# A change to a kernel

A Trainium2 kernel in raw Bass. Each change is traced through the code before it is run; then its result is given, and at the end why.

## The inputs

From the reference program:

~~~python
kernel_name = 'mk_prb_d4_jaxref_r8_f64f32'
~~~

The reference program's inputs, by name, type and shape:

~~~text
L0_attn_x: float32 [8, 512, 128]
L0_attn_Wqkv: float32 [128, 384]
L0_attn_Wproj: float32 [128, 128]
L0_attn_bproj: float32 [128]
L0_attn_q_scale: float32 [8]
L0_attn_k_scale: float32 [8]
L0_ffn_gate_w: float32 [10, 128]
L0_ffn_gate_b: float32 [10]
L0_ffn_expert_w: float32 [8, 128, 128]
L0_ffn_expert_b: float32 [8, 128]
L1_attn_Wq: float32 [64, 128]
L1_attn_bq: float32 [64]
L1_attn_Wk: float32 [64, 128]
L1_attn_bk: float32 [64]
L1_attn_Wv: float32 [64, 128]
L1_attn_bv: float32 [64]
L1_attn_decay: float32 [64]
L1_attn_Wo: float32 [128, 64]
L1_attn_bo: float32 [128]
L1_ffn_gate_w: float32 [8, 128]
L1_ffn_w1: float32 [8, 128, 128]
L1_ffn_w2: float32 [8, 128, 128]
L2_attn_Wq: float32 [512, 128]
L2_attn_Wk: float32 [512, 128]
L2_attn_Wv: float32 [1024, 128]
L2_ffn_w1_w: float32 [512, 128]
L2_ffn_w1_s: float32 [512]
L2_ffn_w2_w: float32 [512, 128]
L2_ffn_w2_s: float32 [512]
L2_ffn_h1_w: float32 [512, 512]
L2_ffn_h1_s: float32 [512]
L2_ffn_h2_w: float32 [512, 512]
L2_ffn_h2_s: float32 [512]
L2_ffn_w3_w: float32 [128, 512]
L2_ffn_w3_s: float32 [128]
L3_attn_xw: float32 [128]
L3_attn_rW: float32 [128, 128]
L3_attn_kW: float32 [128, 128]
L3_attn_vW: float32 [128, 128]
L3_attn_gW: float32 [128, 128]
L3_attn_r_la: float32 [64, 128]
L3_attn_r_lb: float32 [128, 64]
L3_attn_r_ll: float32 [128]
L3_attn_k_la: float32 [64, 128]
L3_attn_k_lb: float32 [128, 64]
L3_attn_k_ll: float32 [128]
L3_attn_v_la: float32 [64, 128]
L3_attn_v_lb: float32 [128, 64]
L3_attn_v_ll: float32 [128]
L3_attn_g_la: float32 [64, 128]
L3_attn_g_lb: float32 [128, 64]
L3_attn_g_ll: float32 [128]
L3_attn_d_la: float32 [64, 128]
L3_attn_d_lb: float32 [128, 64]
L3_attn_d_ll: float32 [128]
L3_attn_ln_w: float32 [8]
L3_attn_ln_b: float32 [8]
L3_attn_oW: float32 [128, 128]
L3_attn_init_state: float32 [16, 8, 8]
L3_attn_u: float32 [128]
L3_ffn_W1: float32 [512, 128]
L3_ffn_b1: float32 [512]
L3_ffn_W2: float32 [128, 512]
L3_ffn_b2: float32 [128]
~~~

## The kernel

This version passes the check below. Parts that the changes do not touch are left out, as marked.

~~~python
from contextlib import ExitStack
import numpy as np
import concourse.bass as bass
from concourse import mybir
F32 = mybir.dt.float32
BF16 = mybir.dt.bfloat16
ALU = mybir.AluOpType
ACT = mybir.ActivationFunctionType
AX_X = mybir.AxisListType.X
B, T, D = 8, 512, 128
NTOK = B * T
P = 128
NBLK = T // P
NT = NTOK // P
EPS = 1e-5
H0, HD0 = 16, 8
E0, E0_TRUE = 10, 8
# ... lines 18 to 71 left out
def packed(v):
# ... lines 73 to 76 left out
    first = {
# ... lines 78 to 137 left out
    return [common, first, second, third, third_whole, fourth]
# ... lines 139 to 152 left out
def layer_norm(nc, ctx, sh, xc, ps, x_loaded=None):
# ... lines 154 to 157 left out
    def ahead(eng, n, first, second, between=None):
        for b in range(n):
            first(b)
        if between:
            between(eng)
        with eng.Fori(0, B - n) as b:
            first(b + n)
# ... lines 165 to 167 left out
    def tensor(pe):
        def mean(b):
# ... lines 170 to 179 left out
        ahead(pe, 3, mean, variance, between)
# ... lines 181 to 183 left out
            nc.vector.tensor_tensor(xc[:, at(b)], x[:, at(b)], ps[:, b, :], ALU.subtract).then_inc(centred, 1)
        def scale(b):
            dve.wait_ge(rstd_done, b + 1)
            nc.vector.tensor_tensor(xn[:, at(b)], xc[:, at(b)], xn[:, at(b)], ALU.mult).then_inc(normed, 1)
        ahead(dve, 4, centre, scale)
    def scalar(act):
        def square(b):
            act.wait_ge(centred, b + 1)
            nc.scalar.activation(xn[:, at(b)], xc[:, at(b)], ACT.Square).then_inc(squared, 1)
        def rstd(b):
            act.wait_ge(var_done, b + 1)
            nc.scalar.activation(xn[:, at(b)], ps[:, b, :], ACT.Ln, bias=sh["eps"][:, 0:1])
            act.drain()
            nc.scalar.activation(xn[:, at(b)], xn[:, at(b)], ACT.Exp, scale=-0.5).then_inc(rstd_done, 1)
        act.wait_ge(sh["eps_set"], 2)
        ahead(act, 2, square, rstd)
    return tensor, vector, scalar, normed
def gate_logits(nc, xn, gate, ps, n, tiles):
    for t in tiles:
        last = nc.tensor.matmul(ps[:, t * n:(t + 1) * n], xn[:, t * P:(t + 1) * P], gate, start=True, stop=True)
    return last
def over(a, n):
    return a.unsqueeze(2).broadcast_to([a.shape[0], a.shape[1], n])
def probabilities(nc, dve, lg, stat, exped_in, exped, n):
    nc.vector.reduce_max(stat[:, 0:NT], lg[:, :, :], AX_X)
    dve.drain()
    nc.vector.tensor_tensor(lg[:, :, :], lg[:, :, :], over(stat[:, 0:NT], n), ALU.subtract).then_inc(exped_in, 1)
    dve.wait_ge(exped, 1)
    nc.vector.reduce_sum(stat[:, 0:NT], lg[:, :, :], AX_X)
    dve.drain()
    nc.vector.reciprocal(stat[:, NT:2 * NT], stat[:, 0:NT])
    dve.drain()
    nc.vector.tensor_tensor(lg[:, :, :], lg[:, :, :], over(stat[:, NT:2 * NT], n), ALU.mult)
    dve.drain()
def precedence(nc, dve, p, first, n):
    for e in range(n):
        for others, before in ((slice(0, e), ALU.is_ge), (slice(e, n), ALU.is_gt)):
            count = others.stop - others.start
            if count:
                nc.vector.tensor_tensor(first[:, :, e, others], p[:, :, others], over(p[:, :, e], count), before)
    dve.drain()
AHEAD1 = 5
VARIANCES_AHEAD1 = 3
SCALED_AHEAD1 = 1
def slot0(use):
    return ring_order0().index(use) % RING0
def centre_bank1(b):
    first, second, last = (2 * slot0(("centre1", n)) for n in range(3))
    return [first, first + 1, second, last, last + 1, BANK_Y0, first, first + 1][b]
def variance_bank1(b):
    return BANK_O0 if b % 2 else 2 * slot0(("centre1", 1)) + 1
SETS = H0
LAG = 2
# ... lines 237 to 247 stand in the diff
            if s in (0, 1):
                order.append(("rep", b, 2 + s))
            if s == 2 and b + 1 < B:
                order.append(("qk", b + 1))
            if s == 3 and b > 0:
                order.append(("nd", b - 1))
            if s == 5 and b + 1 < B:
                order.append(("v", b + 1))
            if s == 7 and b + 1 < B:
                order.append(("ms", b + 1))
            if s in (14, 15) and b + 1 < B:
                order.append(("rep", b + 1, s - 14))
    return order + [("nd", B - 1)] + [("centre1", n) for n in range(3)]
def layer0_mix(nc, sh):
    x, xn, w = sh["x"], sh["xn"], sh["w"][0]
    turn_of = {use: n for n, use in enumerate(ring_order0())}
    with ExitStack() as ctx:
        sb = lambda name, shape, dt=F32: ctx.enter_context(nc.sbuf_tensor(name, shape, dt))
        sem = lambda name: ctx.enter_context(nc.semaphore(name))
        stacks = {"q": [sb(f"q_stack{i}", [P, 4, T]) for i in range(2)],
                  "k": [sb(f"k_stack{i}", [P, 4, T]) for i in range(2)]}
        sel = sb("sel", [P, 4, P])
        v = [sb(f"v{i}", [P, NBLK, H0, 32]) for i in range(2)]
        probs = [sb(f"probs0_{i}", [P, 4, T]) for i in range(3)]
        qk, sq, inv = sb("qk", [P, 2, T]), sb("sq", [P, 2, T]), sb("inv", [P, 2, T])
        high, low = sb("qk_high", [P, 2, T]), sb("qk_low", [P, 2, T])
        o_sb = sb("o_sb", [P, 4, T])
        nd, rden, on = sb("nd", [P, 2, T]), sb("rden", [P, T]), sb("on", [P, T])
        cwb = sb("cwb", [P, E0_TRUE, T])
        cwT = sb("cwT", [E0_TRUE, T])
        xe = sb("xe", [P, 3, T])
        lg, rank = sh["logits0"], sb("rank0", [P, NT, E0])
        first = cwb[:, :, :].rearrange("p e t -> p (e t)")[:, 0:NT * E0 * E0].rearrange("p (t e f) -> p t e f", t=NT, e=E0)
        stat, cw, cw_rows = sb("stat0", [P, 3 * NT]), sb("cw0", [P, NT, E0_TRUE]), sb("cw_rows0", [P, 2, P])
        bound = sb("bound", [P, 12])
        ps_ring = sh["ps01"][:, 0:2 * RING0, :].rearrange("p (r k) t -> p r k t", k=2)
        ps_o, ps_y = (sh["ps01"][:, n, :] for n in (BANK_O0, BANK_Y0))
        ring_done = [sem(f"ring0_done{i}") for i in range(RING0)]
        ring_read = [sem(f"ring0_read{i}") for i in range(RING0)]
        padded = sem("padded")
        sel_ready = sem("sel_ready")
        bound_ready = sem("bound_ready")
        squared, inv_ready = sem("squared"), sem("inv_ready")
        scaled = sem("scaled")
        split_ready = sem("split_ready")
        pv_done = sem("pv_done")
        o_copied, on_ready = sem("o_copied"), sem("on_ready")
        xe_ready, xe_used = sem("xe_ready"), sem("xe_used")
        y_done, x_added = sem("y_done"), sem("x_added")
        cw_loaded, biased = sem("cw_loaded"), sem("biased")
        route_pe, route_dve, exp_out, cw_stored = (sem(n) for n in ("route_pe", "route_dve", "exp_out", "cw_stored"))
        LOGITS, TURNED = 1, 2
        EXP_IN, COMBINED, ROWS = 1, 2, 3
# ... lines 301 to 304 left out
        taken_order = ("first s0", "first r0", "first s1", "first r1", "first s2", "first r2", "first s3", "first s4", "first r3", "first r4",
# ... lines 306 to 327 left out
        def _(sp):
# ... lines 329 to 333 left out
            sp.wait_ge(route_dve, ROWS)
            to = sh["cw_dram"].rearrange("e (k t p) -> k t e p", k=2, p=P)
            for k in range(2):
                sp.dma_start(to[k], cw_rows[:, k, :]).then_inc(cw_stored, 16)
            sp.wait_ge(cw_stored, 32)
            for b in range(B):
                if b:
                    sp.wait_ge(xe_ready, b * E0_TRUE)
                    sp.wait_ge(biased, b)
                here = sh["cw_dram"][:, at(b)]
                sp.dma_start(cwb[:, :, :], here.unsqueeze(0).broadcast_to([P, E0_TRUE, T])).then_inc(cw_loaded, 16)
                sp.dma_start(cwT[:, :], here).then_inc(cw_loaded, 16)
        @block.gpsimd
        def _(pool):
            for i in range(2):
                nc.gpsimd.memset(v[i][:, :, :, 9:32], 0.0).then_inc(padded, 1)
                nc.gpsimd.memset(v[i][:, :, :, 8:9], 1.0).then_inc(padded, 1)
            for b in range(B):
                was_read(pool, ("qk", b))
                nc.gpsimd.tensor_tensor(sq[:, :, :], qk[:, :, :], qk[:, :, :], ALU.mult).then_inc(squared, 1)
        @block.scalar
        def _(act):
            nc.scalar.preload_act_table_set("natural_log_exp_and_others")
            def first_rms(n):
                ps, read = filled(act, ("ms", 0))
                half = inv[:, n, :]
                taken = nc.scalar.activation(half, ps[:, n, :], ACT.Ln, bias=bound[:, 8:9])
                if n == 1:
                    taken.then_inc(read, 1)
                act.drain()
                nc.scalar.activation(half, half, ACT.Exp, scale=0.5)
                act.drain()
                nc.scalar.activation(half, half, ACT.Ln, bias=bound[:, 9:10])
                act.drain()
                nc.scalar.activation(half, half, ACT.Exp, scale=-1.0).then_inc(inv_ready, 1)
            def rms(b, step):
                if step == 0:
                    ps, read = filled(act, ("ms", b))
                    act.wait_ge(scaled, b)
                    nc.scalar.activation(inv[:, :, :], ps, ACT.Ln, bias=bound[:, 8:9]).then_inc(read, 1)
                elif step == 1:
                    nc.scalar.activation(inv[:, :, :], inv[:, :, :], ACT.Exp, scale=0.5)
                elif step == 2:
                    nc.scalar.activation(inv[:, :, :], inv[:, :, :], ACT.Ln, bias=bound[:, 9:10])
                else:
                    nc.scalar.activation(inv[:, :, :], inv[:, :, :], ACT.Exp, scale=-1.0).then_inc(inv_ready, 2)
                act.drain()
            def first_square(g):
                act.wait_ge(norm0_dve, norm0_order.index(f"c{g}") + 1)
                nc.scalar.activation(of_group(xn, g), centred_group(g), ACT.Square).then_inc(norm_taken, 1)
            def first_root(g):
                ps, read = filled(act, ("var", g))
                root = of_group(xn, g)
                nc.scalar.activation(root, ps[:, 0:len(GROUPS0[g]), :], ACT.Ln, bias=sh["eps"][:, 0:1]).then_inc(read, 1)
                act.drain()
                nc.scalar.activation(root, root, ACT.Exp, scale=-0.5).then_inc(norm_taken, 1)
            act.wait_ge(sh["eps_set"], 2)
# ... lines 391 to 400 stand in the diff
            for b in range(B):
                for s in range(SETS):
                    n = b * SETS + s
                    if n >= 3:
                        act.wait_ge(pv_done, n - 2)
                    if n == 1:
                        act.wait_ge(norm0_dve, len(norm0_order))
                    if n == ROUTED_AT:
                        act.wait_ge(route_dve, EXP_IN)
                        nc.scalar.activation(lg[:, :, :], lg[:, :, :], ACT.Exp).then_inc(exp_out, 1)
                    for half in range(2):
                        ps, read = filled(act, ("s", b, s, half))
                        nc.scalar.activation(probs[n % 3][:, 2 * half:2 * half + 2, :], ps, ACT.Exp,
                                             scale=float(HD0) ** -0.5).then_inc(read, 1)
                    if b + 1 < B and 7 <= s < 11:
                        rms(b + 1, s - 7)
            def square1(b):
                act.wait_ge(norm1_done, done_order.index(f"c{b}") + 1)
                nc.scalar.activation(xn[:, at(b)], bank1(centre_bank1(b)), ACT.Square).then_inc(norm_taken, 1)
            def rstd1(b):
                act.wait_ge(norm1_done, done_order.index(f"v{b}") + 1)
                nc.scalar.activation(xn[:, at(b)], bank1(variance_bank1(b)), ACT.Ln, bias=sh["eps"][:, 0:1]).then_inc(norm_taken, 1)
                act.drain()
                nc.scalar.activation(xn[:, at(b)], xn[:, at(b)], ACT.Exp, scale=-0.5).then_inc(norm_taken, 1)
            square1(0)
            for b in range(1, AHEAD1):
                square1(b)
                if b <= VARIANCES_AHEAD1:
                    rstd1(b - 1)
        @block.vector
        def _(dve):
            def bounds():
                nc.vector.tensor_tensor(bound[:, 0:8], w["qs_row"], w["ks_row"], ALU.mult)
                dve.drain()
                nc.vector.scalar_tensor_tensor(bound[:, 0:8], bound[:, 0:8], -1.0, bound[:, 0:8], ALU.mult, ALU.max)
                dve.drain()
                nc.vector.reduce_max(bound[:, 8:9], bound[:, 0:8], AX_X)
                dve.drain()
                nc.vector.tensor_scalar(bound[:, 11:12], w["shift_row"], bound[:, 8:9], -BOUND0, ALU.mult, ALU.mult)
                nc.vector.tensor_copy(bound[:, 10:11], w["shift_row"])
                dve.drain()
                nc.vector.memset(bound[:, 8:9], 2.0 ** -63)
                nc.vector.memset(bound[:, 9:10], 1e-8).then_inc(bound_ready, 1)
            def take_qk(b):
                ps, read = filled(dve, ("qk", b))
                nc.vector.tensor_copy(qk[:, :, :], ps).then_inc(read, 1)
            def take_v(b):
                ps, read = filled(dve, ("v", b))
                if b > 1:
                    dve.wait_ge(pv_done, (b - 1) * SETS)
                nc.vector.tensor_copy(v[b % 2][:, :, :, 0:8], ps[:, 0, :].rearrange("p (m h c) -> p m h c", m=NBLK, c=8)
                                      ).then_inc(read, 1)
            def first_scale_qk(n, scale):
# ... lines 454 to 470 left out
            def take_rep(b, i):
                name, n = ("q", "k")[i % 2], i // 2
                ps, read = filled(dve, ("rep", b, i))
                nc.vector.tensor_scalar(single(stacks[name][b % 2][:, 2 * n:2 * n + 2, :]), ps,
                                        bound[:, 10 + i % 2:11 + i % 2], None, ALU.add).then_inc(read, 1)
            def copy_o(b, g):
                dve.wait_ge(pv_done, b * SETS + 4 * g + 4)
                if b:
                    filled(dve, ("nd", b - 1))
                nc.vector.tensor_copy(o_sb[:, g, :], ps_o[:, :]).then_inc(o_copied, 1)
            def weigh(b, e):
                n = b * E0_TRUE + e
                if e == 0:
                    dve.wait_ge(cw_loaded, b * 32 + 32)
                if n >= 3:
                    dve.wait_ge(xe_used, n - 2)
                nc.vector.tensor_tensor(xe[:, n % 3, :], xn[:, at(b)], cwb[:, e, :], ALU.mult).then_inc(xe_ready, 1)
# ... lines 488 to 497 left out
                nc.vector.tensor_tensor(on[:, part], nd[:, 0, part], rden[:, part], ALU.mult).then_inc(on_ready, 1)
            def add(b):
                dve.wait_ge(y_done, b + 1)
                nc.vector.scalar_tensor_tensor(x[:, at(b)], ps_y[:, :], w["bproj0"], x[:, at(b)],
                                               ALU.add, ALU.add).then_inc(x_added, 1)
            def route_start():
                dve.wait_ge(route_pe, LOGITS)
                nc.vector.tensor_tensor(lg[:, :, :], ps_y[:, 0:NT * E0].rearrange("p (t e) -> p t e", e=E0),
                                        w["gate0_b"].unsqueeze(1).broadcast_to([P, NT, E0]), ALU.add)
                dve.drain()
                nc.vector.reduce_max(stat[:, 0:NT], lg[:, :, :], AX_X)
                dve.drain()
                nc.vector.tensor_tensor(lg[:, :, :], lg[:, :, :], over(stat[:, 0:NT], E0), ALU.subtract).then_inc(route_dve, 1)
            def route_probs():
                dve.wait_ge(exp_out, 1)
                nc.vector.reduce_sum(stat[:, 0:NT], lg[:, :, :], AX_X)
                dve.drain()
                nc.vector.reciprocal(stat[:, NT:2 * NT], stat[:, 0:NT])
                dve.drain()
                nc.vector.tensor_tensor(lg[:, :, :], lg[:, :, :], over(stat[:, NT:2 * NT], E0), ALU.mult)
                dve.drain()
            def route():
                nc.vector.reduce_sum(rank[:, :, :], first[:, :, :, :], AX_X)
                dve.drain()
                nc.vector.tensor_scalar(rank[:, :, :], rank[:, :, :], 1.5, None, ALU.is_lt)
                dve.drain()
                nc.vector.tensor_tensor(cw[:, :, :], lg[:, :, 0:E0_TRUE], rank[:, :, 0:E0_TRUE], ALU.mult)
                dve.drain()
                nc.vector.reduce_sum(stat[:, 0:NT], cw[:, :, :], AX_X)
                dve.drain()
                nc.vector.tensor_scalar(stat[:, NT:2 * NT], stat[:, 0:NT], 0.0, None, ALU.is_le)
                dve.drain()
                nc.vector.tensor_tensor(stat[:, 0:NT], stat[:, 0:NT], stat[:, NT:2 * NT], ALU.add)
                dve.drain()
                nc.vector.reciprocal(stat[:, 2 * NT:3 * NT], stat[:, 0:NT])
                dve.drain()
                nc.vector.tensor_tensor(cw[:, :, :], cw[:, :, :], over(stat[:, 2 * NT:3 * NT], E0_TRUE),
                                        ALU.mult).then_inc(route_dve, 1)
            def store_rows():
                dve.wait_ge(route_pe, TURNED)
                nc.vector.tensor_copy(cw_rows[:, :, :], ps_y[:, 0:2 * P].rearrange("p (k c) -> p k c", k=2)).then_inc(route_dve, 1)
            def first_centre(g):
                ps, read = filled(dve, ("mean", g))
                nc.vector.tensor_tensor(centred_group(g), of_group(x, g), ps[:, 0:len(GROUPS0[g]), :], ALU.subtract).then_inc(read, 1)
                dve.drain()
                dve.sem_inc(norm0_dve, 1)
            def first_scale(g):
                dve.wait_ge(norm_taken, taken_order.index(f"first r{g}") + 1)
                nc.vector.tensor_tensor(of_group(xn, g), centred_group(g), of_group(xn, g), ALU.mult).then_inc(norm0_dve, 1)
            nc.vector.memset(sh["eps"][:, 0:1], EPS).then_inc(sh["eps_set"], 1)
            nc.vector.memset(sh["eps"][:, 1:2], 1.0).then_inc(sh["eps_set"], 1)
            first_centre(0)
            first_centre(1)
            first_scale(0)
# ... lines 552 to 559 stand in the diff
            nc.vector.tensor_copy(single(sel[:, :, :]), w["select"].rearrange("p (s c) -> p s c", c=P)).then_inc(sel_ready, 1)
            first_centre(4)
            first_scale_qk(0, "qs_col")
            first_scale_qk(1, "ks_col")
            take_rep(0, 0)
            take_rep(0, 1)
            first_scale(3)
# ... lines 567 to 590 stand in the diff
                    weigh(b, 1)
                    add(b - 1)
                    weigh(b, 2)
                    copy_o(b, 1)
                    weigh(b, 3)
# ... lines 596 to 617 stand in the diff
            divide(B - 1, 0)
            divide(B - 1, 1)
            for b in range(SCALED_AHEAD1):
                dve.wait_ge(norm_taken, taken_order.index(f"r{b}") + 1)
                nc.vector.tensor_tensor(xn[:, at(b)], bank1(centre_bank1(b)), xn[:, at(b)], ALU.mult)
            add(B - 1)
        @block.tensor
        def _(pe):
            def project(b, n):
                ps, done = empty(pe, ("qk", b))
                if b == 0 and n == 0:
                    pe.wait_ge(sh["w_loaded"][0], 16)
                last = nc.tensor.matmul(ps[:, n, :], w["wq0" if n == 0 else "wk0"], xn[:, at(b)], start=True, stop=True)
                if n == 1:
                    last.then_inc(done, 1)
            def project_v(b):
                ps, done = empty(pe, ("v", b))
                for m in range(NBLK):
                    last = nc.tensor.matmul(ps[:, 0, m * P:(m + 1) * P], xn[:, b * T + m * P:b * T + (m + 1) * P], w["wv0"],
                                            start=True, stop=True)
                last.then_inc(done, 1)
            def mean_square(b, n):
                ps, done = empty(pe, ("ms", b))
                pe.wait_ge(squared, b + 1)
                last = nc.tensor.matmul(ps[:, n, :], sh["common"]["mean_head"], sq[:, n, :], start=True, stop=True)
                if n == 1:
                    last.then_inc(done, 1)
            def replicate(b, i):
                n, pair = i % 2, i // 2
                ps, done = empty(pe, ("rep", b, i))
                pe.wait_ge(split_ready, 2 * b + 1 + n)
                for part, of in enumerate((high, low)):
                    for k in range(2):
                        rows = slice(32 * (2 * pair + k), 32 * (2 * pair + k) + 32)
                        last = nc.tensor.matmul(ps[:, k, :], single(sel[rows, 2 * n + part, :]), single(of[rows, n, :]),
                                                start=(part == 0), stop=(part == 1))
                last.then_inc(done, 1)
            def scores(b, s, half):
                g, m = s // 4, s % 4
                ps, done = empty(pe, ("s", b, s, half))
                if half == 0 and m == 0 and g in (0, 2):
                    was_read(pe, ("rep", b, g))
                    was_read(pe, ("rep", b, g + 1))
                for k in range(2):
                    rows = slice(32 * (2 * half + k), 32 * (2 * half + k) + 32)
                    last = nc.tensor.matmul(ps[:, k, :], single(stacks["k"][b % 2][rows, g, m * P:(m + 1) * P]),
                                            single(stacks["q"][b % 2][rows, g, :]), start=True, stop=True)
                last.then_inc(done, 1)
            def times_v(n):
                b, s = n // SETS, n % SETS
                g, m = s // 4, s % 4
                was_read(pe, ("s", b, s, 0))
                was_read(pe, ("s", b, s, 1))
                if m == 0:
# ... lines 672 to 686 left out
            def expert(b, e):
                if e == 0 and b:
                    pe.wait_ge(x_added, b)
                n = b * E0_TRUE + e
                pe.wait_ge(xe_ready, n + 1)
                nc.tensor.matmul(ps_y[:, :], w["expert0"][:, e * P:(e + 1) * P], xe[:, n % 3, :],
                                 start=(e == 0), stop=False).then_inc(xe_used, 1)
            def expert_bias(b):
                pe.wait_ge(cw_loaded, b * 32 + 32)
                nc.tensor.matmul(ps_y[:, :], w["expert0_b"][0:E0_TRUE, :], cwT[:, :], start=False, stop=False).then_inc(biased, 1)
            def output(b):
                pe.wait_ge(on_ready, 2 * b + 2)
                nc.tensor.matmul(ps_y[:, :], w["wproj0"], on[:, :], start=False, stop=True).then_inc(y_done, 1)
            def centre1(b):
                empty(pe, ("centre1", (0, 0, 1, 2, 2)[b]))
                pe.wait_ge(x_added, b + 1)
                nc.tensor.matmul(bank1(centre_bank1(b)), sh["common"]["centre_all"], x[:, at(b)], start=True, stop=True).then_inc(norm1_done, 1)
            def square_mean1(b):
                pe.wait_ge(norm_taken, taken_order.index(f"c{b}") + 1)
                if b > 1:
                    pe.wait_ge(norm_taken, taken_order.index(f"v{b - 2}") + 1)
                elif b:
                    pe.wait_ge(o_copied, B * 4)
                nc.tensor.matmul(bank1(variance_bank1(b)), sh["common"]["mean_all"], xn[:, at(b)], start=True, stop=True).then_inc(norm1_done, 1)
            def turn_cw():
                pe.wait_ge(route_dve, COMBINED)
                for k in range(2):
                    last = nc.tensor.transpose(ps_y[:, k * P:(k + 1) * P],
                                               cw[:, :, :].rearrange("p (k t) e -> p k (t e)", k=2)[:, k, :],
                                               sh["common"]["ident"])
                last.then_inc(route_pe, 1)
            def first_mean(g):
                ps, done = empty(pe, ("mean", g))
                for n, b in enumerate(GROUPS0[g]):
                    if b in (0, B // 2):
                        pe.wait_ge(sh["x_loaded"][b // (B // 2)], 16)
                    last = nc.tensor.matmul(ps[:, n, :], sh["common"]["mean_all"], x[:, at(b)], start=True, stop=True)
                last.then_inc(done, 1)
            def first_variance(g):
                ps, done = empty(pe, ("var", g))
                pe.wait_ge(norm_taken, taken_order.index(f"first s{g}") + 1)
                for n, b in enumerate(GROUPS0[g]):
                    last = nc.tensor.matmul(ps[:, n, :], sh["common"]["mean_all"], xn[:, at(b)], start=True, stop=True)
                last.then_inc(done, 1)
            def normed(g):
                pe.wait_ge(norm0_dve, norm0_order.index(f"x{g}") + 1)
            def logits(g):
                normed(g)
                return gate_logits(nc, xn, w["gate0"], ps_y, E0, range(GROUPS0[g][0] * NBLK, (GROUPS0[g][-1] + 1) * NBLK))
            pe.wait_ge(sh["common_loaded"], 16)
            first_mean(0)
            first_mean(1)
            first_variance(0)
            first_mean(2)
            first_variance(1)
            normed(0)
            project(0, 0)
            project(0, 1)
# ... lines 745 to 762 stand in the diff
                    scores(b, s, 0)
# ... lines 764 to 778 stand in the diff
                        if s == 2:
                            project(b + 1, 0)
                            project(b + 1, 1)
                        if s == 5:
                            project_v(b + 1)
                        if s == 7:
                            mean_square(b + 1, 0)
                            mean_square(b + 1, 1)
                        if s in (14, 15):
                            replicate(b + 1, s - 14)
# ... lines 789 to 800 stand in the diff
                        times_v(n)
            for n in range(B * SETS - LAG, B * SETS):
                times_v(n)
            centre1(0)
            place(B - 1, 0)
            place(B - 1, 1)
            centre1(1)
            square_mean1(0)
            centre1(2)
            square_mean1(1)
            centre1(3)
            square_mean1(2)
            output(B - 1)
            centre1(4)
WAYS1 = 8
HS1 = 4
LEAD1 = 6
HALF1, FIRST1 = 4, 2
UP_SPLIT = 4
PIECES = 16
SCORES_MOVED = 32
CENTRE2, SQUARE2, VARIANCE2, ROOT2, SCALE2 = 42, 44, 48, 50, 52
STEPS1 = 9
BANK_LOGITS = centre_bank1(2)
BANK_COUNT, BANK_QV, BANK_K, BANK_KT, BANK_VT, BANK_A, BANK_S = (n for n in range(8) if n != BANK_LOGITS)
BANK_O, BANK_TURN = BANK_LOGITS, BANK_COUNT
def layer1_route_and_attend(nc, sh):
    x, xn, w = sh["x"], sh["xn"], sh["w"][1]
    with ExitStack() as ctx:
        sb = lambda name, shape, dt=F32: ctx.enter_context(nc.sbuf_tensor(name, shape, dt))
        sem = lambda name: ctx.enter_context(nc.semaphore(name))
        pr = sb("n1_prob", [P, NT, E1])
        first = sb("n1_first", [P, NT, E1, E1])
        tie = sb("n1_tie", [P, NT, E1, E1])[:, :, :, :]
        rank = sb("n1_rank", [P, NT, E1])
        mass = sb("n1_mass", [P, NT, E1])
        stat = sb("n1_stat", [P, 3 * NT])
        prk = sb("n1_prk", [P, 2, E1, 16])
        rkk = sb("n1_rkk", [P, 2, E1, 16])
        prT = sb("n1_prT", [P, 2 * P])
        rkT = sb("n1_rkT", [P, 2 * P])
        ge, eq = (a[:, :, :, :].rearrange("p k e g -> p (k e g)") for a in (prk, rkk))
        cum = sh["score_rows"]
        ones = mass[:, :, :].rearrange("p t e -> p (t e)")
        s = sb("n1_small", [P, 5])
        compared = first[:, :, :, :].rearrange("p t e f -> p (t e f)")
        thr, moves, above, last_tie, unused = (s[:, i:i + 1] for i in range(5))
        cand, cnt, passed = (sb(f"n1_{n}", [P, WAYS1 - 1]) for n in ("cand", "count", "passed"))
        lnd, lnd_row = sb("lnd", [P, 1]), sb("lnd_row", [P, DS])
        d_o, d_v = sb("d_o", [P, C1]), sb("d_v", [P, DS])
        d_later = sb("d_later", [P, NC1 - 1, DS])
        qv, k = sb("qv1", [P, 2, T]), sb("k1", [DS, 2, T])
        kv = sb("kv1", [P, 2, NBLK, 2 * DS])
        later = [sb(f"later1_{m}", [P, NC1 - 1 - 2 * m, DS]) for m in range(NBLK)]
# ... lines 855 to 879 left out
        def _(pe):
# ... lines 881 to 912 left out
            def outputs(b):
# ... lines 914 to 919 left out
                for first in range(NBLK // 2):
                    for half in range(2):
                        m = first + half * NBLK // 2
                        nc.tensor.matmul(ps[half * DS:(half + 1) * DS, BANK_O, first * P:(first + 1) * P], kv[:, b % 2, m, DS:2 * DS],
                                         inside[:, b % 2, m, :], start=True, stop=False)
                    for c in range(2 * first, 2 * first + 2):
# ... lines 926 to 955 left out
            def logits(b):
                if b == 0:
                    pe.wait_ge(sh["w_loaded"][1], 16)
                pe.wait_ge(normed, max(b, 2) - SCALED_AHEAD1 + 1)
                return gate_logits(nc, xn, w["gate1"], ps[:, BANK_LOGITS, :], E1, range(b * NBLK, (b + 1) * NBLK))
# ... lines 961 to 966 left out
            logits(0)
            square_mean(6)
            logits(1)
            square_mean(7)
            for b in range(2, B):
                last = logits(b)
# ... lines 973 to 1092 left out
        def _(dve):
# ... lines 1094 to 1102 left out
            precedence(nc, dve, pr, first, E1)
            nc.vector.reduce_sum(rank[:, :, :], first[:, :, :, :], AX_X)
            nc.vector.tensor_tensor(tie, first[:, :, :, :],
# ... lines 1106 to 1152 left out
def layer1_experts(nc, sh):
    x, xn, w = sh["x"], sh["xn"], sh["w"][1]
    with ExitStack() as ctx:
# ... lines 1156 to 1176 left out
        def _(sp):
            sp.wait_ge(sh["moved"], 16)
            for half in range(2 * B):
                if half >= 3:
                    sp.wait_ge(hs_ready, (half - 2) * HALF1)
                first = HALF1 * (half % 2)
                for e, done in ((0, first_loaded), (FIRST1, score_loaded[0])) if half == 0 else ((0, score_loaded[half % 3]),):
                    end = FIRST1 if done is first_loaded else HALF1
                    rows = sh["score_dram"][first + e:first + end, at(half // 2)]
# ... lines 1186 to 1233 left out
        def _(dve):
            def weigh(b, e):
                n = b * E1 + e
                half, i = n // HALF1, n % HALF1
                if n == 0:
                    dve.wait_ge(first_loaded, SCORES_MOVED)
                elif i == 0 or n == FIRST1:
                    dve.wait_ge(score_loaded[half % 3], 16 * (half // 3 + 1))
                dve.wait_ge(h_ready, n + 1)
                if n >= 3:
                    dve.wait_ge(down_done, n - 2)
                nc.vector.tensor_tensor(hs[:, n % 3, :], h[:, n % HS1, :], score[half % 3][:, i, :], ALU.mult).then_inc(hs_ready, 1)
# ... lines 1246 to 1252 left out
            for b in range(B):
                for e in range(E1):
                    weigh(b, e)
# ... lines 1256 to 1325 left out
def ring_order2():
    order = []
    for b in range(B):
# ... lines 1329 to 1332 left out
        if b + 1 < B:
            order.append(("mean", b + 1))
        for p in range(PAIRS):
            for s in range(HALVES):
# ... lines 1337 to 1344 left out
                if b + 1 < B and s == 2 and p == 1:
                    order.append(("var", b + 1))
# ... lines 1347 to 1357 left out
        last = nc.tensor.matmul(out, single(lhsT), single(rhs), start=(start and n == 0), stop=(stop and n == 2))
    return last
def layer2_mix(nc, sh):
# ... lines 1361 to 1364 left out
    with ExitStack() as ctx:
# ... lines 1366 to 1453 left out
        def _(act):
# ... lines 1455 to 1457 left out
            def rstd(b):
                ps, read = filled(act, ("var", b))
# ... lines 1460 to 1473 left out
            def take_v(b, m):
                ps, read = filled(act, ("v", b, m))
                nc.scalar.activation(v[:, m, :, 0:D], ps.rearrange("p a (h d) -> p (a h) d", d=D), ACT.Copy).then_inc(read, 1)
# ... lines 1477 to 1491 left out
            for b in range(B):
                for t in range(FT):
                    tanh(b, t)
                    take_high(b, "qk"[t % 2], t // 2)
                    take_v(b, t)
# ... lines 1497 to 1512 left out
        def _(dve):
            def centre(b):
                ps, read = filled(dve, ("mean", b))
# ... lines 1516 to 1627 left out
        def _(pe):
            def weight(name, first, n=P):
                return wh[name][:, first:first + n], wl[name][:, first:first + n]
            def average(b, name, of):
                ps, done = empty(pe, (name, b))
                if name == "var":
# ... lines 1634 to 1744 left out
            for b in range(B):
# ... lines 1746 to 1766 left out
                if b + 1 < B:
                    average(b + 1, "mean", x[:, at(b + 1)])
                for p in range(PAIRS):
                    for s in range(HALVES):
# ... lines 1771 to 1780 left out
                        if b + 1 < B and s == 2:
                            if p == 1:
                                average(b + 1, "var", sq[:, :])
# ... lines 1784 to 1789 left out
def ring_order3():
    order = []
    for a, b, c in turns3():
        at_turn = [("v_0", b), ("v_1", b), ("la_rk", a), ("la_vg", a), ("la_d", a), ("u", b), ("var", c), ("v_2", b), ("lb_d", a),
# ... lines 1794 to 1797 left out
def layer3_mix(nc, sh):
# ... lines 1799 to 1801 left out
    with ExitStack() as ctx:
# ... lines 1803 to 1936 left out
        def _(act):
# ... lines 1938 to 1941 left out
            def rms(c):
                nc.scalar.preload_act_table_set("natural_log_exp_and_others")
                ps, read = filled(act, ("var", c))
# ... lines 1945 to 1971 left out
            def take_v(a):
                ps, read = filled(act, ("v", a))
                if a:
                    act.wait_ge(vu_ready, a)
                nc.scalar.activation(v[:, :], ps, ACT.Copy).then_inc(read, 1)
                act.drain()
                act.sem_inc(v_ready, 1)
# ... lines 1979 to 1984 left out
            for a, b, c in turns3():
# ... lines 1986 to 2001 left out
                if a is not None:
                    nc.scalar.activation(single(xn_high[:, a % 2, :]), xn[:, at(a)], ACT.Copy).then_inc(rk_ready, 1)
                    take_v(a)
        @block.vector
        def _(dve):
# ... lines 2007 to 2063 left out
            def bounds():
                dve.wait_ge(scale_step, SCALED)
                nc.vector.tensor_scalar(bound[:, 0:2], ps_y[:, 0:2], 1.0 / FF, 1e-8, ALU.mult, ALU.max)
                dve.drain()
                nc.vector.tensor_scalar(bound[:, 2:4], bound[:, 0:2], 0.5, None, ALU.mult)
                nc.vector.tensor_scalar(bound[:, 4:6], bound[:, 0:2], -0.5, None, ALU.mult)
                dve.drain()
                dve.sem_inc(scale_step, 1)
            dve.wait_ge(sh["w_loaded"][4], 16)
            for a, b, c in turns3():
# ... lines 2074 to 2088 left out
                if a == 0:
                    bounds()
# ... lines 2091 to 2117 left out
        def _(pe):
# ... lines 2119 to 2161 left out
            for a, b, c in turns3():
# ... lines 2163 to 2176 left out
                if c is not None:
                    pe.wait_ge(squared, c + 1)
                    multiply(("var", c), (mean_head, sq[:, :]))
# ... lines 2180 to 2239 left out
def program(nc, x_dram, packs_dram, packs_width, out):
    with ExitStack() as top:
        sem = lambda name: top.enter_context(nc.semaphore(name))
        sb = lambda ctx, name, shape: ctx.enter_context(nc.sbuf_tensor(name, shape, F32))
        sh = {
# ... lines 2245 to 2247 left out
            "cw_dram": nc.dram_tensor("combine_by_expert", (E0_TRUE, NTOK), F32, kind="Internal").ap(),
# ... lines 2249 to 2258 left out
        with ExitStack() as ctx:
            sh["w"][0] = pack(ctx, 1)
            sh["logits0"] = ctx.enter_context(nc.sbuf_tensor("logits0", [P, NT, E0], F32))
# ... lines 2262 to 2298 left out
~~~

## The check

Each version is built for the chip and then run in the instruction-level simulator with its race detector on. The run must end, and the outputs must be finite and agree with the reference within bounds. A version can fail by a data race, a semaphore race, a deadlock, NaN or inf, wrong values, a read of memory that it has not written, or a refusal by the build. The simulator fills memory that was never written with NaN and refuses most reads of bytes that still belong to an earlier tile.

## Change 1, to the kernel above

~~~diff
--- before.py
+++ after.py
@@ -237,11 +237,11 @@
 BANK_O0, BANK_Y0 = 6, 7
 BOUND0 = float(HD0)
 RING0 = 3
-ROUTED_AT = 3
+ROUTED_AT = 5
 GROUPS0 = ((0,), (1,), (2, 3), (4, 5), (6, 7))
 def ring_order0():
     order = [("mean", 0), ("mean", 1), ("var", 0), ("mean", 2), ("var", 1), ("qk", 0), ("mean", 3), ("var", 2), ("v", 0),
-             ("mean", 4), ("ms", 0), ("var", 3), ("var", 4), ("rep", 0, 0), ("rep", 0, 1)]
+             ("ms", 0), ("mean", 4), ("var", 3), ("rep", 0, 0), ("rep", 0, 1), ("var", 4)]
     for b in range(B):
         for s in range(SETS):
             order += [("s", b, s, 0), ("s", b, s, 1)]
@@ -391,10 +391,10 @@
             for g in range(3):
                 first_square(g)
                 first_root(g)
-            first_square(3)
             act.wait_ge(bound_ready, 1)
             first_rms(0)
             first_rms(1)
+            first_square(3)
             first_square(4)
             first_root(3)
             first_root(4)
@@ -552,8 +552,8 @@
             first_centre(2)
             first_scale(1)
             dve.wait_ge(sh["w_loaded"][0], 16)
+            bounds()
             take_qk(0)
-            bounds()
             first_centre(3)
             first_scale(2)
             take_v(0)
@@ -567,24 +567,35 @@
             first_scale(4)
             for b in range(B):
                 follows = b + 1 < B
+                if b == 1:
+                    weigh(0, 0)
+                    weigh(0, 1)
                 take_rep(b, 2)
+                if b == 1:
+                    weigh(0, 2)
                 take_rep(b, 3)
+                if b:
+                    copy_o(b - 1, 3)
+                if b == 1:
+                    weigh(0, 3)
+                    weigh(0, 4)
+                if follows:
+                    take_qk(b + 1)
+                if b == 1:
+                    weigh(0, 5)
                 if b == 0:
                     route_start()
-                    route_probs()
-                    precedence(nc, dve, lg, first, E0)
-                if b:
-                    copy_o(b - 1, 3)
-                if follows:
-                    take_qk(b + 1)
-                if b == 0:
-                    route()
                 if b:
                     take_nd(b - 1)
                     divide(b - 1, 0)
                     divide(b - 1, 1)
+                if b == 1:
+                    weigh(0, 6)
+                    weigh(0, 7)
+                if b == 0:
+                    take_v(b + 1)
                 copy_o(b, 0)
-                if follows:
+                if b and follows:
                     take_v(b + 1)
                 if b:
                     weigh(b, 0)
@@ -596,22 +607,19 @@
                     weigh(b, 4)
                     weigh(b, 5)
                 else:
+                    route_probs()
+                    precedence(nc, dve, lg, first, E0)
+                    route()
+                    copy_o(b, 1)
                     store_rows()
-                    copy_o(b, 1)
                 if follows:
                     scale_qk(b + 1)
-                if b == 0:
-                    weigh(b, 0)
-                    weigh(b, 1)
-                    weigh(b, 2)
                 copy_o(b, 2)
-                for e in range(6 if b else 3, E0_TRUE):
-                    if b == 0 and e == 5:
-                        take_rep(b + 1, 0)
-                    weigh(b, e)
-                if b and follows:
+                if b:
+                    weigh(b, 6)
+                    weigh(b, 7)
+                if follows:
                     take_rep(b + 1, 0)
-                if follows:
                     take_rep(b + 1, 1)
             copy_o(B - 1, 3)
             take_nd(B - 1)
@@ -745,18 +753,18 @@
             first_mean(3)
             first_variance(2)
             project_v(0)
+            mean_square(0, 0)
+            mean_square(0, 1)
             first_mean(4)
             logits(0)
-            mean_square(0, 0)
-            mean_square(0, 1)
             logits(1)
             first_variance(3)
             logits(2)
-            first_variance(4)
             pe.wait_ge(sel_ready, 1)
             pe.wait_ge(padded, 4)
             replicate(0, 0)
             replicate(0, 1)
+            first_variance(4)
             for b in range(B):
                 follows = b + 1 < B
                 for s in range(SETS):
@@ -764,15 +772,22 @@
                     scores(b, s, 1)
                     if s in (0, 1):
                         replicate(b, 2 + s)
-                        if b == 0:
-                            last = logits(3 + s)
-                            if s == 1:
-                                last.then_inc(route_pe, 1)
-                    if s == 6 and b == 0:
+                    if b == 0 and s in (1, 2):
+                        last = logits(2 + s)
+                        if s == 2:
+                            last.then_inc(route_pe, 1)
+                    if b == 0 and s == 11:
                         turn_cw()
                     if b and s == 3:
                         place(b - 1, 0)
                         place(b - 1, 1)
+                    if b == 1 and s < 5:
+                        if s == 0:
+                            pe.wait_ge(route_dve, ROWS)
+                        for e in ((0, 1), (2, 3), (4, 5), (6,), (7,))[s]:
+                            expert(0, e)
+                        if s == 4:
+                            expert_bias(0)
                     if b and s == 6:
                         output(b - 1)
                     if follows:
@@ -789,12 +804,7 @@
                     if b:
                         if s >= 8:
                             expert(b, s - 8)
-                    elif s >= 13:
-                        if s == 13:
-                            pe.wait_ge(route_dve, ROWS)
-                        for e in ((0, 1), (2, 3, 4), (5, 6, 7))[s - 13]:
-                            expert(b, e)
-                    if s == 15:
+                    if b and s == 15:
                         expert_bias(b)
                     n = b * SETS + s - LAG
                     if n >= 0:
~~~

### Trace

1. The diff, hunk by hunk.
 - `ROUTED_AT` goes 3 to 5, and `ring_order0` puts `("ms",0)` before `("mean",4)` and `("var",4)` after `("rep",0,1)`. This touches the three ring slots of `ps01` and `ring0_done/read`.
 - ACT prologue: `first_square(3)` moves after `first_rms(1)`. It touches `norm_taken`, `inv`, `xn`.
 - DVE prologue: `bounds()` goes before `take_qk(0)`. It touches `bound`, `qk`.
 - DVE loop: for b=0 the route is split up, `take_v(1)` goes before `copy_o(0,0)`, and no `weigh(0,e)` remains in b=0. All eight move into iteration b=1 around `take_rep`, `copy_o(0,3)`, `take_qk(2)`. It touches `xe`, `cwb`, `xe_ready`, `xe_used`, `pv_done`.
 - PE prologue: `mean_square(0,*)` comes before `first_mean(4)`, and `first_variance(4)` after `replicate(0,1)`.
 - PE loop: `logits(3)` and `logits(4)` at s=1,2; `turn_cw` at s=11; `expert(0,e)` at b=1, s=0..4; the bias at s=4. It touches `ps_y`, `route_pe`, `route_dve`.

2. Does the PE prologue follow the ring order? Emission is mean0, mean1, var0, mean2, var1, qk0, mean3, var2, v0, ms0, mean4, var3, rep00, rep01, var4. The list gives the same sequence, with indices 0 to 14. Slots: ms0 0, mean4 1, var3 2, rep00 0, rep01 1, var4 2. It closes on that list.

3. Do the prologue waits cycle? ms0 takes slot 0 after mean3, read by `first_centre(3)`. It waits `squared` ≥ 1, from Pool after `take_qk(0)`, which DVE issues before `first_centre(3)`. mean4 takes slot 1 after var2, read by `first_root(2)`. var3 takes slot 2 after v0, read by `take_v(0)`. rep00 needs ms0 read, which `first_rms(1)` signals. rep01 needs mean4 read, which `first_centre(4)` signals. var4 needs var3 read by `first_root(3)`, which ACT reaches after c4. No edge points backwards.

4. Are `norm_taken` indices still right? `taken_order` has "first r2", "first s3", "first s4", "first r3", "first r4". ACT issues root 2, the two rms steps, square 3, square 4, root 3, root 4. The rms steps do not increment `norm_taken`. The order agrees. DVE's centre/scale sequence c0 c1 x0 c2 x1 c3 x2 c4 x3 x4 is not moved either.

5. `bounds()` reads `w["qs_row"]` and `w["ks_row"]`; the line above it is still `dve.wait_ge(sh["w_loaded"][0], 16)`. ACT still has `act.wait_ge(bound_ready, 1)` before `first_rms(0)`. Closed.

6. Iteration b=0, start. DVE runs `take_rep(0,2)`, `take_rep(0,3)`, `take_qk(1)`, `route_start()`. PE gives rep02 at s=0, rep03 at s=1, then `logits(4)` with its `route_pe` increment and `project(1,*)` at s=2. ACT blocks at n=5 on `EXP_IN`; PE needs only sets before 3 read to pass s=2. DVE therefore reaches `route_start` and ACT goes on.

7. Is `take_v(1)` before `copy_o(0,0)` a cycle? Continue the ring: s(0,0) 15,16; rep02 17; s(0,1) 18,19; rep03 20; s(0,2) 21,22; qk1 23; s(0,3) 24,25; s(0,4) 26,27; s(0,5) 28,29; v1 30. v1 is slot 0, last held by 27, which ACT reads at n=4. PE issues `project_v(1)` at s=5, and the next group's first product `times_v(4)` only comes at s=6. So no cycle arises there.

8. Middle of b=0. `copy_o(0,0)` needs `pv_done` 4, given by `times_v(3)` at s=5. `route_probs`, `precedence`, `route` need only `exp_out`, given by ACT at n=5. `first` lies in `cwb`, but SP loads `cwb` only after `sp.wait_ge(route_dve, ROWS)`, and `store_rows()` gives that third increment after `route()` has read `first`. `copy_o(0,1)` needs `pv_done` 8, from `times_v(7)` at s=9. At s=11 `turn_cw` waits for `COMBINED`, given before `copy_o(0,1)`. `store_rows` then gets `TURNED`. `scale_qk(1)` gets its roots from `rms(1, 0..3)` at sets 7 to 10. `copy_o(0,2)` needs 12, from `times_v(11)` at s=13. rep(1,0) at s=14 and rep(1,1) at s=15 are taken after it. Iteration 0 completes.

9. Iteration b=1 on DVE, in program order:
 - `weigh(0,0)`, `weigh(0,1)`: wait for `cw_loaded` 32, which SP supplies without PE.
 - `take_rep(1,2)`, then `weigh(0,2)`; `xe_ready` is 3.
 - `take_rep(1,3)`.
 - `copy_o(0,3)`: `dve.wait_ge(pv_done, b * SETS + 4 * g + 4)` with b=0, g=3, so 16.
 - `weigh(0,3)`: `xe_ready` would become 4.

10. The same stretch on PE. At b=1, s=0: scores, `replicate(1,2)`, `expert(0,0)`, `expert(0,1)` with `xe_ready` ≥ 1 and 2, then n = 16+0-2 = 14, `times_v(14)`. At s=1: scores, `replicate(1,3)`, then `for e in ((0, 1), (2, 3), (4, 5), (6,), (7,))[s]` gives e=2 and e=3. `expert(0,2)` waits `xe_ready` ≥ 3 and passes. `expert(0,3)` runs `pe.wait_ge(xe_ready, n + 1)`, that is ≥ 4. Only after it does n = 16+1-2 = 15 bring `times_v(15)`.

11. Can `pv_done` be 16 before `times_v(15)`? The increment itself is in left-out lines, but ACT waits `pv_done` ≥ n-2 before reusing `probs[n % 3]`, last used by set n-3, and `take_v(b)` uses `(b - 1) * SETS`. Both fix one increment per set. After `times_v(14)` the value is 15. DVE stands at `copy_o(0,3)` for 16.

12. Can `xe_ready` reach 4 otherwise? Its printed increment is in `weigh`, once per expert, matching SP's `b * E0_TRUE`. Weighs 0, 1, 2 are issued; weigh 3 stands behind `copy_o(0,3)` in the DVE stream. In the passing code all of `weigh(0,*)` came in iteration 0, before any wait for 16, so this knot did not exist. Now DVE waits for `times_v(15)`, which stands behind `expert(0,3)` in PE's stream, which waits for DVE's `weigh(0,3)`. The Trainium skill's architecture overview gives each engine its own instruction stream, joined to the others only through semaphores. No third engine supplies either count.

13. Remaining places. The wait `ROWS` at b=1, s=0 was met in iteration 0. `expert(0,0)` starts `ps_y` with `start=True` after that wait, so `store_rows` has read the bank. The bias waits for `cw_loaded` 32, which is met. `add(0)` follows `output(0)` at s=6. None blocks ahead of the knot.

14. Weighing. The prologue, the ring and the route of iteration 0 are ordered by their waits. The cycle of steps 9 to 12 depends on no timing: PE at `expert(0,3)`, DVE at `copy_o(0,3)`. ACT then starves for scores and the kernel never ends. The forecast is a deadlock early in block 1 of layer 0.

Verdict before the run: it deadlocks (chance of passing: 3 in 100).

### Result

The version deadlocked.

~~~text
DeadlockException: Deadlock detected!
simulate(): machine quiescent with 21 timeline(s) still parked — deadlock:
  core 0 I-101: parked on SemWait { wait: SyncWait { sync_type: semaphore, id: 115, ant_name: Some("ring0_read2"), wait_mode: sem_ge_imm, wait_value: Some(21), wait_reg: None }, receive_overhead_ns: 35 }
  core 0 I-1046: parked on SemWait { wait: SyncWait { sync_type: semaphore, id: 123, ant_name: Some("pv_done"), wait_mode: sem_ge_imm, wait_value: Some(16), wait_reg: None }, receive_overhead_ns: 7 }
[cut]
~~~

## Trying a fix

Step 12 found it: I-1046, parked on `pv_done` 16, is `copy_o(0, 3)`. `ring0_read2` 21 fits Pool's wait for qk 2, ring entry 62. The rest is cut. Likewise `expert(0, 5)` precedes `project(2, 0)`, but `weigh(0, 5)` follows `take_qk(2)`. Both experts must run one set later.

~~~diff
--- before.py
+++ after.py
@@ -785,5 +785,5 @@
                         if s == 0:
                             pe.wait_ge(route_dve, ROWS)
-                        for e in ((0, 1), (2, 3), (4, 5), (6,), (7,))[s]:
+                        for e in ((0, 1), (2,), (3, 4), (5, 6), (7,))[s]:
                             expert(0, e)
                         if s == 4:
~~~

At s=1 only `expert(0, 2)` stands before `times_v(15)`. Experts 3 and 4 need weighs issued before `take_qk(2)`; expert 5 comes after `project(2, 1)`, and expert 6 after both `place(0, ...)` calls that `take_nd(0)` needs. Weighs 3 to 7 need `xe_used` 1 to 5, all given in time. Order and counts of the experts stay. The risk is a hidden wait in `divide` or `place`, or a race elsewhere in the change. Chance of passing: 88 in 100.

The patched version passed the check.

The pass confirms that the two orders, mended together, clear the deadlock; neither was tested alone, and the patched version was not run on a chip. It is a cure: it keeps the change and only moves experts 3 and 5 one set later.

"I-1046 ... is `copy_o(0, 3)`" is not certain: ACT's wait at n = 18 also asks for 16. "must run one set later" is too strong: by the printed code, issuing `weigh(0, 3)` before `copy_o(0, 3)` and `weigh(0, 5)` before `take_qk(2)` would also break the two cycles.

## Why change 1 failed

Each engine runs its own instruction stream, and only semaphores join the streams; the code and the Trainium skill's architecture overview give this rule. So a count must not be awaited in one stream ahead of work that the stream supplying the count needs first. A chip would hang too (not run).

The second knot falls under the same rule: `take_qk(2)` awaits `project(2, 1)`, while `expert(0, 5)`, ahead of it in PE's stream, awaits `weigh(0, 5)` behind `take_qk(2)`. Before the change, the weighs and experts of block 0 all stood in block 0, ahead of both block 1 waits.

The trace in hindsight. Steps 9 to 12 decided it, and they hold. The message confirms a wait for 16 without naming its engine; it does not print PE's wait.

Step 14 is loose in a detail: ACT does not starve for scores first. It parks at n = 18 on `pv_done` 16, the wait that stands before `filled`.

Step 13 is incomplete: it went through the remaining places without the second cycle. The failing run stops before reaching it, and the patched version removes it together with the first.

Step 11 took one `pv_done` increment per product from other waits, since the increment is left out; the parked 16 fits that. The pass of the patched version supports the ring and prologue closures of steps 2 to 5 in the simulator.

To carry over. When work is moved across a block boundary in two engine streams, line up each engine's waits in issue order: every producer that the other engine needs before signalling must stand ahead of the wait for that signal, here each `weigh` against `copy_o` and `take_qk`. After finding one cycle, go on through the later sets for the next.
